# A change to a kernel

A Trainium2 kernel in raw Bass. Each change is traced through the code before it is run; then its result is given, and at the end why.

## The inputs

From the reference program:

~~~python
kernel_name = 'mk_flamingo_gated_d1_seqx_r4_b0d138'
~~~

The reference program's inputs, by name, type and shape:

~~~text
x: float32 [2, 512, 1024]
ctx_4096: float32 [2, 1024, 1024]
g_xattn: float32 [1]
g_ffn: float32 [1]
L0_xattn_x1_scale: float32 [1]
L0_xattn_x1_zp: float32 [1]
L0_xattn_x2_scale: float32 [1]
L0_xattn_x2_zp: float32 [1]
L0_ffn_gate_t: int32 [3584, 1024]
L0_ffn_up_t: int32 [3584, 1024]
L0_ffn_down_t: int32 [1024, 3584]
L0_ffn_gate_s: float32 [3584]
L0_ffn_up_s: float32 [3584]
L0_ffn_down_s: float32 [1024]
~~~

## The kernel

This version passes the check below.

~~~python
from contextlib import ExitStack
import concourse.bass as bass
from concourse import mybir
ALU = mybir.AluOpType
ACT = mybir.ActivationFunctionType
AX = mybir.AxisListType
F32 = mybir.dt.float32
F16 = mybir.dt.float16
I32 = mybir.dt.int32
RMAX = bass.bass_isa.ReduceOp.max
P = 128
HALF = 512
EPS = 1e-5
MAGIC = 1.5 * 2.0 ** 23
QMIN, QMAX, QMID = 0.0, 255.0, 128.0
XSCALE = 1024.0
SEED = float(0x5F3759DF)
def flamingo_block(nc, x, ctx_in, gu_t, down_t, gate_up_s, down_s,
                   scalars, out):
    B, S, H = x.shape
    FT = gu_t.shape[0]
    KT = H // P
    TT = S // P
    NH = H // HALF
    FX = 16
    U = 4
    assert B == 2 and TT == 4 and NH == 2 and S == HALF and FT % U == 0 and FX == TT * U
    N_X = [0, 0]
    N_G0 = N_X[0] + TT
    N_X[1] = N_G0 + FX
    N_G0B = N_X[1] + 1 + TT
    N_D0 = N_G0B + FT - FX
    N_G1 = N_D0 + TT
    N_D1 = N_G1 + FT
    POOL_LO = 2
    POOL_SUM = 4
    N_SUM = KT - POOL_SUM
    A_SLOTS = ((0, 0), (0, 1), (1, 0), (2, 0))
    x_rows = x.rearrange("b (t p) h -> (b t) p h", p=P)
    out_rows = out.rearrange("b (t p) h -> (b t) p h", p=P)
    ctx_rows = ctx_in.rearrange("b (k p) n -> b k p n", p=P)
    with ExitStack() as stack:
        def sb(name, shape, dt):
            return stack.enter_context(nc.sbuf_tensor(name, shape, dt))
        def sem(name):
            return stack.enter_context(nc.semaphore(name))
        ps = stack.enter_context(nc.psum_tensor("ps", [P, 4, 2, HALF], F32))
        ps_all = ps[:, :, :, :].rearrange("p s h n -> p (s h n)")
        ps16 = ps_all.bitcast(F16).rearrange("p (s h n) -> p s h n", s=4, h=2)
        hid = sb("hid", [P, FT, 2, HALF], F16)
        down = sb("down", [P, FT, H], F16)
        ring = sb("ring", [P, 2, 2, KT, P], F16)
        xT = sb("xT", [P, KT, 2, S], F16)
        x1 = sb("x1", [P, B * TT, H], F32)
        gu_stage = sb("gu_stage", [P, 2, 2 * H], I32)
        down_stage = sb("down_stage", [P, H], I32)
        silu = sb("silu", [P, 2, HALF], F32)
        hfull = sb("hfull", [P, 2, HALF], F32)
        down_scale = sb("down_scale", [P, H], F32)
        dtmp = sb("dtmp", [P, 2, HALF], F32)
        q_sum, pool_sum = (dtmp[:, j, :].bitcast(F16) for j in range(2))
        hid_tail = hid[:, FX:FT, :, :].rearrange("p f a n -> p (f a n)")
        q_ctx = hid_tail[:, 0:KT * H].rearrange("p (k n) -> p k n", k=KT)
        aT = hid_tail[:, KT * H:KT * H + KT * S].rearrange("p (k n) -> p k n", k=KT)
        down_head = down[:, 0:FX, :].rearrange("p f n -> p (f n)").bitcast(F32)
        ctx0_stage = down_head.rearrange("p (k n) -> p k n", k=KT)
        down_tail = down[:, FX:FT, :].rearrange("p f n -> p (f n)")
        a_q = down_tail[:, 0:TT * H].rearrange("p (t n) -> p t n", t=TT)
        tail32 = down_tail[:, TT * H:].bitcast(F32).rearrange("p (c n) -> p c n", n=H)
        xq_tmp = tail32[:, 0, :]
        ctx1_stage = tail32[:, 2:4, :]
        xq_tmps0 = [tail32[:, t, :] for t in range(TT)]
        y0 = [ctx0_stage[:, t, :] for t in range(TT)]
        junk = [y0[:2], [tail32[:, 2, :], tail32[:, 3, :]]]
        y_own = silu[:, :, :].rearrange("p a n -> p (a n)")
        hl_own = hfull[:, :, :].rearrange("p a n -> p (a n)").bitcast(F16).rearrange("p (c n) -> p c n", c=2)
        hl0 = [down[:, 2 * (TT + t):2 * (TT + t) + 2, :] for t in range(TT)]
        ident = sb("ident", [P, P], F16)
        ones = sb("ones", [P, P], F16)
        c1_parts = sb("c1_parts", [P, 2, P], F16)
        scal = sb("scal", [P, 6], F32)
        S1, Z1, S2, Z2, GX, GF = (scal[:, j:j + 1] for j in range(6))
        der = sb("der", [P, 20], F32)
        (R1, R2, C1, C2, KC, CC, TX, TF, BND, POW, IPW, DSC, MG, MU, NG, NU, CCK, CC2) = (
            der[:, j:j + 1] for j in range(18))
        mm_in = der[:, 12:14]
        mm_out = sb("mm_out", [P, 2], F32)
        gus = sb("gus", [P, 2, FT], F32)
        gs_eff = sb("gs_eff", [P, FT], F32)
        us_eff = sb("us_eff", [P, FT], F32)
        stats = sb("stats", [P, TT, 2, 6], F32)
        meanvar = sb("meanvar", [P, TT, 2], F32)
        newton = sb("newton", [P, 3, TT], F32)
        ln1 = sb("ln1", [P, TT, 2], F32)
        ln2 = sb("ln2", [P, 3, B * TT], F32)
        x1_sum = sb("x1_sum", [P, B * TT], F32)
        rows = sb("rows", [P, TT], F32)
        rowc = sb("rowc", [P, TT], F32)
        consts_in = sem("consts_in")
        ffn_scale_in = sem("ffn_scale_in")
        x_in = [sem(f"x_in{t}") for t in range(B * TT)]
        x_half_in = sem("x_half_in")
        ctx0_in = [sem(f"ctx0_in{k}") for k in range(KT)]
        ctx1_in = [sem(f"ctx1_in{j}") for j in range(2)]
        gu_in = [sem(f"gu_in{j}") for j in range(2)]
        down_in = sem("down_in")
        out_done = sem("out_done")
        pool_step = sem("pool_step")
        ident_ready = sem("ident_ready")
        scale_max = sem("scale_max")
        dve_step = sem("dve_step")
        act_step = sem("act_step")
        consts_ready = sem("consts_ready")
        tanh_ready = sem("tanh_ready")
        maxes_ready = sem("maxes_ready")
        ln1_ready = sem("ln1_ready")
        xq_normed = sem("xq_normed")
        mean_ready = sem("mean_ready")
        squares_ready = sem("squares_ready")
        xq_affine = sem("xq_affine")
        a_ready = sem("a_ready")
        rows_ready = sem("rows_ready")
        ctx_affine = sem("ctx_affine")
        ctx_affine2 = sem("ctx_affine2")
        rowc_ready = sem("rowc_ready")
        x_ready = sem("x_ready")
        q_ready = sem("q_ready")
        aT_ready = sem("aT_ready")
        ctx_summed = sem("ctx_summed")
        pool_summed = sem("pool_summed")
        column_done = sem("column_done")
        a_turned = sem("a_turned")
        cross_done = sem("cross_done")
        y_ready = sem("y_ready")
        hi_ready = sem("hi_ready")
        lo_ready = sem("lo_ready")
        pool_lo_ready = sem("pool_lo_ready")
        y_turned = sem("y_turned")
        xT_hi = sem("xT_hi")
        xT_lo = sem("xT_lo")
        slot_free = sem("slot_free")
        gate_cast = sem("gate_cast")
        up_cast = sem("up_cast")
        down_cast = sem("down_cast")
        gate_done = sem("gate_done")
        up_done = sem("up_done")
        silu_ready = sem("silu_ready")
        hid_hi = sem("hid_hi")
        hid_lo = sem("hid_lo")
        down_done = sem("down_done")
        out_ready = sem("out_ready")
        block = stack.enter_context(nc.Block())
        @block.sync
        def _(sp):
            sp.dma_start(x1[:, 0, :], x_rows[0]).then_inc(x_in[0], 16)
            sp.dma_start(scal[:, :], scalars.partition_broadcast(P)).then_inc(consts_in, 16)
            for t in range(1, TT - 1):
                sp.dma_start(x1[:, t, :], x_rows[t]).then_inc(x_in[t], 16)
            for n, arrived in enumerate((x_in[TT - 1], x_half_in)):
                cols = slice(n * HALF, (n + 1) * HALF)
                sp.dma_start(x1[:, TT - 1, cols], x_rows[TT - 1][:, cols]).then_inc(arrived, 16)
            for k in range(KT):
                sp.dma_start(ctx0_stage[:, k, :], ctx_rows[0, k]).then_inc(ctx0_in[k], 16)
            sp.dma_start(gus[:, :, :], gate_up_s).then_inc(ffn_scale_in, 16)
            sp.dma_start(down_scale[:, :], down_s.partition_broadcast(P)).then_inc(ffn_scale_in, 16)
            for f in range(2):
                sp.dma_start(gu_stage[:, f, :], gu_t[f]).then_inc(gu_in[f], 16)
            for t in range(TT, 2 * TT):
                sp.dma_start(x1[:, t, :], x_rows[t]).then_inc(x_in[t], 16)
            def load_gu(count, f, j):
                sp.wait_ge(gate_cast, count - 1)
                sp.wait_ge(up_cast, count - 1)
                sp.dma_start(gu_stage[:, j % 2, :], gu_t[f]).then_inc(gu_in[j % 2], 16)
            def load_down(f, first=False):
                if not first:
                    sp.wait_ge(down_cast, f)
                sp.dma_start(down_stage[:, :], down_t[f]).then_inc(down_in, 16)
            def turn_a(i, first):
                for j in range(U):
                    if j < 2:
                        if not first:
                            sp.wait_ge(q_ready, KT + 2 * i + j - 1)
                        else:
                            sp.wait_ge(a_ready, TT)
                        sp.dma_start(ctx1_stage[:, j, :], ctx_rows[1, 2 * i + j]).then_inc(ctx1_in[j], 16)
                    load_down(i * U + j, first=first and j == 0)
                    load_gu(i * U + j + 3, i * U + j + 3, j + 1)
            load_gu(2, 2, 0)
            turn_a(0, True)
            with sp.Fori(1, FX // U) as i:
                turn_a(i, False)
            with sp.Fori(FX // U, FT // U - 1) as i:
                for j in range(U):
                    load_down(i * U + j)
                    load_gu(i * U + j + 3, i * U + j + 3, j + 1)
            for j in range(U):
                f = FT - U + j
                load_down(f)
                load_gu(f + 3, (f + 3) % FT, j + 1)
            with sp.Fori(0, FT // U - 1) as i:
                for j in range(U):
                    load_gu(i * U + j + 3 + FT, i * U + j + 3, j + 1)
            load_gu(2 * FT - 1, FT - 1, 1)
        @block.gpsimd
        def _(pool):
            nc.gpsimd.memset(ident[:, :], 0.0).then_inc(pool_step, 1)
            nc.gpsimd.memset(ones[:, :], 1.0).then_inc(ident_ready, 1)
            pool.wait_ge(pool_step, 1)
            nc.gpsimd.affine_select(out=ident[:, :], in_=ident[:, :], compare_op=ALU.not_equal, fill=1.0,
                                    base=0, pattern=[[-1, P]], channel_multiplier=1).then_inc(ident_ready, 1)
            pool.wait_ge(consts_ready, 1)
            for k in range(1, KT, 2):
                tile = ctx0_stage[:, k, :]
                pool.wait_ge(ctx0_in[k], 16)
                nc.gpsimd.tensor_scalar(tile, tile, R2, Z2, ALU.mult, ALU.add).then_inc(ctx_affine2, 1)
            for k in range(1, POOL_SUM):
                if k > 1:
                    pool.wait_ge(pool_summed, k - 1)
                pool.wait_ge(q_ready, k + 1)
                nc.gpsimd.tensor_tensor(pool_sum, q_ctx[:, 0, :] if k == 1 else pool_sum, q_ctx[:, k, :],
                                        ALU.add).then_inc(pool_summed, 1)
            pool.wait_ge(y_ready, POOL_LO + 1)
            pool.wait_ge(hi_ready, POOL_LO + 1)
            nc.gpsimd.tensor_tensor(hl0[POOL_LO][:, 1, :], y0[POOL_LO], hl0[POOL_LO][:, 0, :],
                                    ALU.subtract).then_inc(pool_lo_ready, 1)
            pool.wait_ge(maxes_ready, 2)
            nc.gpsimd.partition_all_reduce(mm_out[:, :], mm_in, P, RMAX).then_inc(scale_max, 1)
        @block.tensor
        def _(pe):
            def warm_up(n, slot):
                for _ in range(n):
                    pe.matmul(ps[:, slot, 1, 0:P], ones[:, :], ones[:, :], start=True, stop=True)
            def a_transposes(b, t, slot, bank):
                pe.wait_ge(a_ready, b * TT + t + 1)
                for k in range(KT):
                    mm = pe.transpose(ps16[:, slot, bank, k * P:(k + 1) * P],
                                      a_q[:, t, k * P:(k + 1) * P], ident[:, :])
                mm.then_inc(a_turned, 1)
            def cross_k(t, k, last=False):
                for n in range(NH):
                    mm = pe.matmul(ps[:, t, n, :], aT[:, k, t * P:(t + 1) * P],
                                   q_ctx[:, k, n * HALF:(n + 1) * HALF], start=(k == 0), stop=last)
                return mm
            def column_part(slot, alone=False):
                for part in range(2):
                    for n in range(NH):
                        mm = pe.matmul(ps[:, slot, n, :], c1_parts[:, part, :],
                                       q_sum[:, n * HALF:(n + 1) * HALF],
                                       start=(alone and part == 0), stop=(part == 1))
                return mm
            def cross0():
                pe.wait_ge(aT_ready, TT)
                for k in range(KT):
                    pe.wait_ge(q_ready, k + 1)
                    for t in range(TT - 1):
                        cross_k(t, k)
                for k in range(KT // 2):
                    cross_k(TT - 1, k)
                pe.wait_ge(consts_ready, 2)
                pe.wait_ge(ctx_summed, N_SUM)
                for t in range(TT - 1):
                    column_part(t).then_inc(cross_done, 1)
                for k in range(KT // 2, KT):
                    cross_k(TT - 1, k)
                column_part(TT - 1).then_inc(cross_done, 1)
            def cross1():
                pe.wait_ge(slot_free, N_X[1] - 2)
                a_transposes(1, TT - 1, 0, 1)
                pe.wait_ge(q_ready, 2 * KT - 1)
                for t in (1, 0, 2, 3):
                    if t == 0:
                        pe.wait_ge(aT_ready, 2 * TT)
                    pe.wait_ge(slot_free, N_X[1] - 3 + t if t < TT - 1 else N_X[1] + 1)
                    for k in range(KT):
                        if (t, k) == (1, KT - 1):
                            pe.wait_ge(q_ready, 2 * KT)
                        mm = cross_k(t, k, last=(k == KT - 1))
                    if t == 1:
                        pe.wait_ge(ctx_summed, N_SUM + KT)
                        pe.wait_ge(slot_free, N_X[1])
                        column_part(TT - 1, alone=True).then_inc(column_done, 1)
                    else:
                        mm.then_inc(cross_done, 2 if t == 0 else 1)
            def y_transposes(hl, slot):
                for part in range(2):
                    for k in range(KT):
                        mm = pe.transpose(ps16[:, slot, part, k * P:(k + 1) * P],
                                          hl[:, part, k * P:(k + 1) * P], ident[:, :])
                mm.then_inc(y_turned, 1)
            def gate_up_tokens(j, g, cols):
                for k in range(KT):
                    for part in range(2):
                        mm = pe.matmul(ps[:, j, g, cols], ring[:, j % 2, g, k, :], xT[:, k, part, cols],
                                       start=(k == 0 and part == 0), stop=(k == KT - 1 and part == 1))
                return mm
            def gate_up(count, before, j, row=None):
                pe.wait_ge(slot_free, before - 3)
                if row is not None:
                    a_transposes(1, row, j, 1)
                for g, cast, done in ((0, gate_cast, gate_done), (1, up_cast, up_done)):
                    pe.wait_ge(cast, count + 1)
                    if row is not None and g == 1:
                        pe.wait_ge(aT_ready, TT + row + 1)
                    gate_up_tokens(j, g, slice(0, S)).then_inc(done, 1)
            def down_tile(b, t, slot, freed, by_half=False, in_middle=None):
                pe.wait_ge(slot_free, freed)
                order = ([(f, part, n) for n in range(NH) for f in range(FT) for part in range(2)] if by_half
                         else [(f, part, n) for f in range(FT) for part in range(2) for n in range(NH)])
                for at, (f, part, n) in enumerate(order):
                    if (f, part, n) == (FT - 1, 0, 0):
                        pe.wait_ge(hid_lo, (b + 1) * FT)
                        pe.wait_ge(hid_hi, (b + 1) * FT)
                        pe.wait_ge(down_cast, FT)
                    if in_middle and (f, part, n) == (FT // 2, 0, 0):
                        in_middle()
                    mm = pe.matmul(ps[:, slot, n, :], hid[:, f, part, bass.ts(t, P)],
                                   down[:, f, n * HALF:(n + 1) * HALF],
                                   start=(f == 0 and part == 0), stop=(f == FT - 1 and part == 1))
                    if f == FT - 1 and part == 1:
                        mm.then_inc(down_done, 1)
            pe.wait_ge(ident_ready, 2)
            pe.wait_ge(x_half_in, 16)
            warm_up(64, TT - 1)
            pe.wait_ge(xq_normed, 1)
            warm_up(60, TT - 1)
            for t, (slot, bank) in enumerate(A_SLOTS):
                a_transposes(0, t, slot, bank)
                if t % 2:
                    warm_up(14, TT - 1)
            cross0()
            pe.wait_ge(slot_free, N_X[0] + 1)
            warm_up(70, 0)
            pe.wait_ge(squares_ready, TT)
            warm_up(60, 0)
            pe.wait_ge(y_ready, 1)
            warm_up(30, 0)
            def first_half(f):
                pe.wait_ge(xT_lo, TT // 2)
                pe.wait_ge(xT_hi, TT // 2)
                pe.wait_ge(gate_cast, f + 1)
                pe.wait_ge(up_cast, f + 1)
                for g in range(2):
                    gate_up_tokens(f, g, slice(0, S // 2))
            def turn_y0(t):
                pe.wait_ge(slot_free, N_X[0] + t + 1)
                if t == POOL_LO:
                    pe.wait_ge(pool_lo_ready, 1)
                else:
                    pe.wait_ge(lo_ready, t + 1 if t < POOL_LO else t)
                y_transposes(hl0[t], t)
            turn_y0(0)
            turn_y0(1)
            first_half(0)
            turn_y0(2)
            turn_y0(3)
            first_half(1)
            pe.wait_ge(xT_lo, TT)
            pe.wait_ge(xT_hi, TT)
            for f in range(2):
                for g, done in ((0, gate_done), (1, up_done)):
                    gate_up_tokens(f, g, slice(S // 2, S)).then_inc(done, 1)
            for f in range(2, U):
                gate_up(f, N_G0 + f, f)
            with pe.Fori(1, FX // U) as i:
                for j in range(U):
                    gate_up(i * U + j, N_G0 + i * U + j, j, row=i - 1 if j == 0 else None)
            cross1()
            with pe.Fori(FX // U, FT // U) as i:
                for j in range(U):
                    gate_up(i * U + j, N_G0B - FX + i * U + j, j)
            pe.wait_ge(hid_lo, FT - 1)
            pe.wait_ge(hid_hi, FT - 1)
            pe.wait_ge(down_cast, FT - 1)
            with pe.Fori(0, TT // 2) as i:
                for j in range(2):
                    def turn_y1():
                        pe.wait_ge(lo_ready, TT + 2 * i + j)
                        pe.wait_ge(xT_hi, 2 * i + j + TT - 1)
                        pe.wait_ge(xT_lo, 2 * i + j + TT - 1)
                        pe.wait_ge(slot_free, N_D0)
                        y_transposes(hl_own, 2 * j + 1)
                    down_tile(0, i * 2 + j, 2 * j, N_D0 + 2 * i + j - 1, in_middle=turn_y1)
            pe.wait_ge(slot_free, N_G1 - 1)
            pe.wait_ge(xT_lo, 2 * TT)
            pe.wait_ge(xT_hi, 2 * TT)
            with pe.Fori(0, FT // U) as i:
                for j in range(U):
                    if j == 2:
                        pe.wait_ge(slot_free, N_G1)
                    gate_up(FT + i * U + j, N_G1 + i * U + j, j)
            pe.wait_ge(hid_lo, 2 * FT - 1)
            pe.wait_ge(hid_hi, 2 * FT - 1)
            with pe.Fori(0, TT - 1) as t:
                down_tile(1, t, t, N_D1 + t - 3)
            down_tile(1, TT - 1, TT - 1, N_D1 + TT - 4, by_half=True)
        @block.scalar
        def _(act):
            def affine(dst, src, scale, bias):
                return nc.scalar.activation(dst, src, ACT.Identity, scale=scale, bias=bias)
            def rows_affine(b, t, tmp):
                act.wait_ge(xq_normed, b * TT + t + 1)
                affine(tmp, tmp, R1, Z1).then_inc(xq_affine, 1)
            def row_sums(b, t, tmp):
                act.wait_ge(a_ready, b * TT + t + 1)
                if not (isinstance(t, int) and b * TT + t == 0):
                    act.wait_ge(rows_ready, b * TT + t)
                nc.scalar.activation(tmp, a_q[:, t, :], ACT.Copy,
                                     accum_out=rows[:, t:t + 1] if isinstance(t, int) else rows[:, bass.ds(t, 1)]
                                     ).then_inc(rows_ready, 1)
            def ctx_aff(stage):
                affine(stage, stage, R2, Z2).then_inc(ctx_affine, 1)
            def row_part(b):
                act.wait_ge(rows_ready, (b + 1) * TT)
                affine(rowc[:, :], rows[:, :], CC2, CCK).then_inc(rowc_ready, 1)
                act.wait_ge(rowc_ready, b + 1)
                for t in range(TT):
                    row = x1[:, b * TT + t, :]
                    nc.scalar.activation(row, row, ACT.Identity, bias=rowc[:, t:t + 1]).then_inc(x_ready, 1)
            def squares(b):
                for t in range(TT):
                    T = b * TT + t
                    act.wait_ge(mean_ready, T + 1)
                    if t >= 2:
                        act.wait_ge(squares_ready, T - 1)
                    nc.scalar.activation(junk[b][t % 2], x1[:, T, :], ACT.Square, bias=ln2[:, 0, T:T + 1],
                                         accum_out=ln2[:, 1, T:T + 1]).then_inc(squares_ready, 1)
            def aT_copy(b, t, slot, bank):
                act.wait_ge(a_turned, b * TT + t + 1)
                nc.scalar.copy(aT[:, :, bass.ts(t, P)],
                               ps16[:, slot, bank, :].rearrange("p (k m) -> p k m", k=KT)).then_inc(aT_ready, 1)
            def high_part(n, y, hl):
                act.wait_ge(y_ready, n + 1)
                nc.scalar.copy(hl[:, 0, :], y).then_inc(hi_ready, 1)
            def xT_copy(n, t, slot):
                act.wait_ge(y_turned, n + 1)
                nc.scalar.copy(xT[:, :, 0, bass.ts(t, P)],
                               ps16[:, slot, 0, :].rearrange("p (k m) -> p k m", k=KT)).then_inc(xT_hi, 1)
            def store_row(t):
                for n in range(NH):
                    act.wait_ge(out_ready, NH * t + n + 1)
                    act.dma_start(out_rows[t][:, n * HALF:(n + 1) * HALF],
                                  x1[:, t, n * HALF:(n + 1) * HALF]).then_inc(out_done, 16)
            def cast_gate(count, j):
                act.wait_ge(gu_in[j % 2], 16 * (count // 2 + 1) if isinstance(count, int)
                            else (count - j % 2) * 8 + 16)
                nc.scalar.copy(ring[:, j % 2, 0, :, :].rearrange("p k m -> p (k m)"),
                               gu_stage[:, j % 2, 0:H]).then_inc(gate_cast, 1)
            def hidden_step(count, f, before, j, cast=True, before_hi=None):
                act.wait_ge(gate_done, count + 1)
                act.wait_ge(slot_free, before - 1)
                nc.scalar.activation(silu[:, j % 2, :], ps[:, j, 0, :], ACT.Silu,
                                     scale=gs_eff[:, bass.ds(f, 1)]).then_inc(silu_ready, 1)
                if cast:
                    cast_gate(count + 2, j)
                if before_hi:
                    before_hi()
                act.wait_ge(slot_free, before + 1)
                nc.scalar.copy(hid[:, f, 0, :], hfull[:, j % 2, :]).then_inc(hid_hi, 1)
            act.wait_ge(consts_in, 16)
            nc.scalar.activation(der[:, 6:8], scal[:, 4:6], ACT.Tanh).then_inc(tanh_ready, 1)
            act.wait_ge(consts_ready, 1)
            def ctx0_affine(k):
                act.wait_ge(ctx0_in[k], 16)
                ctx_aff(ctx0_stage[:, k, :])
            ctx0_affine(0)
            ctx0_affine(2)
            for t in range(TT):
                rows_affine(0, t, xq_tmps0[t])
            for t, (slot, bank) in enumerate(A_SLOTS):
                aT_copy(0, t, slot, bank)
            ctx0_affine(4)
            ctx0_affine(6)
            for t in range(TT):
                row_sums(0, t, xq_tmp)
            row_part(0)
            for f in range(2):
                cast_gate(f, f)
                nc.scalar.copy(ring[:, f, 1, :, :].rearrange("p k m -> p (k m)"),
                               gu_stage[:, f, H:2 * H]).then_inc(up_cast, 1)
            squares(0)
            for t in range(TT - 1):
                high_part(t, y0[t], hl0[t])
            for t in range(2):
                xT_copy(t, t, t)
            high_part(TT - 1, y0[TT - 1], hl0[TT - 1])
            for t in range(2, TT):
                xT_copy(t, t, t)
            act.wait_ge(consts_ready, 3)
            with act.Fori(0, FX // U) as i:
                for j in range(U):
                    hidden_step(i * U + j, i * U + j, N_G0 + i * U + j, j,
                                before_hi=(lambda: aT_copy(1, i, 0, 1)) if j == U - 1 else None)
                    if j == 0:
                        rows_affine(1, i, xq_tmp)
                    if j == 2:
                        row_sums(1, i, xq_tmp)
                    if j < 2:
                        act.wait_ge(ctx1_in[j], (i + 1) * 16)
                        ctx_aff(ctx1_stage[:, j, :])
            row_part(1)
            squares(1)
            with act.Fori(FX // U, FT // U) as i:
                for j in range(U):
                    hidden_step(i * U + j, i * U + j, N_G0B - FX + i * U + j, j)
            with act.Fori(0, TT // 2) as i:
                for j in range(2):
                    t = i * 2 + j
                    act.wait_ge(y_turned, t + TT)
                    high_part(t + TT, y_own, hl_own)
                    xT_copy(t + TT, t, 2 * j + 1)
                    store_row(t)
            with act.Fori(0, FT // U - 1) as i:
                for j in range(U):
                    hidden_step(FT + i * U + j, i * U + j, N_G1 + i * U + j, j)
            for j in range(U):
                f = FT - U + j
                hidden_step(FT + f, f, N_G1 + f, j, cast=j < U - 2)
            with act.Fori(TT, 2 * TT) as t:
                store_row(t)
            act.wait_ge(out_done, 16 * NH * B * TT)
        @block.vector
        def _(dve):
            chain = [0]
            def link(ins, base=None):
                chain[0] += 1
                ins.then_inc(dve_step, 1)
                dve.wait_ge(dve_step, chain[0] if base is None else base + chain[0])
            def step(ins):
                chain[0] += 1
                ins.then_inc(dve_step, 1)
            def settle():
                dve.wait_ge(dve_step, chain[0])
            V = nc.vector
            def inv_std(var, y):
                h = newton[:, 2, :]
                link(V.tensor_scalar(y.bitcast(I32), var.bitcast(I32), 1, None, ALU.logical_shift_right))
                link(V.tensor_scalar(y.bitcast(I32), y.bitcast(I32), -1.0, SEED, ALU.mult, ALU.add))
                for _ in range(3):
                    link(V.scalar_tensor_tensor(h, y, -0.5, y, ALU.mult, ALU.mult))
                    link(V.tensor_tensor(h, h, var, ALU.mult))
                    link(V.scalar_tensor_tensor(y, h, 1.5, y, ALU.add, ALU.mult))
            def row_stats(b, t):
                dve.wait_ge(x_in[b * TT + t], 16)
                V.bn_stats(stats[:, t, 0, :], x1[:, b * TT + t, 0:HALF])
                if (b, t) == (0, TT - 1):
                    dve.wait_ge(x_half_in, 16)
                step(V.bn_stats(stats[:, t, 1, :], x1[:, b * TT + t, HALF:H]))
            def first_stats():
                settle()
                for t in range(TT):
                    step(V.bn_aggr(meanvar[:, t, :], stats[:, t, :, :].rearrange("p a s -> p (a s)")))
                settle()
                link(V.tensor_scalar(newton[:, 0, :], meanvar[:, :, 1], EPS, None, ALU.add))
                inv_std(newton[:, 0, :], newton[:, 1, :])
                V.tensor_copy(ln1[:, :, 0], meanvar[:, :, 0])
                link(V.tensor_copy(ln1[:, :, 1], newton[:, 1, :]))
            def first_norm(b, t, tmp):
                V.tensor_scalar(tmp, x1[:, t + b * TT, :], ln1[:, t, 0:1], ln1[:, t, 1:2],
                                ALU.subtract, ALU.mult).then_inc(xq_normed, 1)
            def to_integers(tmp, dst, done):
                V.tensor_scalar(dst, tmp, MAGIC, -(MAGIC + QMID), ALU.add, ALU.add).then_inc(done, 1)
            def quantise(tmp, dst, done, base=None):
                link(V.tensor_scalar(tmp, tmp, QMIN, QMAX, ALU.max, ALU.min), base)
                to_integers(tmp, dst, done)
            def quantise_two(tmps, dsts, done):
                for tmp in tmps:
                    step(V.tensor_scalar(tmp, tmp, QMIN, QMAX, ALU.max, ALU.min))
                for j in range(2):
                    dve.wait_ge(dve_step, chain[0] - 1 + j)
                    to_integers(tmps[j], dsts[j], done)
            def add_ctx(n, a, b):
                V.tensor_tensor(q_sum, a, b, ALU.add).then_inc(ctx_summed, 1)
                dve.wait_ge(ctx_summed, n + 1)
            def residual(b):
                if b == 1:
                    dve.wait_ge(column_done, 1)
                    for t in range(TT):
                        dve.wait_ge(x_ready, TT + t + 1)
                        column = V.scalar_tensor_tensor(
                            x1[:, TT + t, :], ps[:, TT - 1, :, :].rearrange("p a n -> p (a n)"), CC,
                            x1[:, TT + t, :], ALU.mult, ALU.add)
                    column.then_inc(slot_free, 1)
                    dve.wait_ge(slot_free, N_X[1] + 1)
                for t in range(TT):
                    T = b * TT + t
                    dve.wait_ge(x_ready, T + 1)
                    dve.wait_ge(cross_done, T + 1)
                    V.scalar_tensor_tensor(x1[:, T, :], ps[:, t, :, :].rearrange("p a n -> p (a n)"), CC,
                                           x1[:, T, :], ALU.mult, ALU.add,
                                           accum_out=x1_sum[:, T:T + 1]).then_inc(slot_free, 1)
                    dve.wait_ge(slot_free, N_X[b] + b + 1 + t)
                    V.tensor_scalar(ln2[:, 0, T:T + 1], x1_sum[:, T:T + 1], -1.0 / H, None,
                                    ALU.mult).then_inc(mean_ready, 1)
                dve.wait_ge(squares_ready, (b + 1) * TT)
                mine = slice(b * TT, (b + 1) * TT)
                link(V.tensor_scalar(newton[:, 0, :], ln2[:, 1, mine], 1.0 / H, EPS, ALU.mult, ALU.add))
                inv_std(newton[:, 0, :], newton[:, 1, :])
                link(V.tensor_scalar(ln2[:, 2, mine], newton[:, 1, :], XSCALE, None, ALU.mult))
            def second_norm(n, y):
                V.tensor_scalar(y, x1[:, n, :], ln2[:, 0, bass.ds(n, 1)], ln2[:, 2, bass.ds(n, 1)],
                                ALU.add, ALU.mult).then_inc(y_ready, 1)
            def low_part(n, y, hl):
                dve.wait_ge(y_ready, n + 1)
                dve.wait_ge(hi_ready, n + 1)
                V.tensor_tensor(hl[:, 1, :], y, hl[:, 0, :], ALU.subtract).then_inc(lo_ready, 1)
            def xT_copy(n, t, slot):
                dve.wait_ge(y_turned, n + 1)
                V.tensor_copy(xT[:, :, 1, bass.ts(t, P)],
                              ps16[:, slot, 1, :].rearrange("p (k m) -> p k m", k=KT)).then_inc(xT_lo, 1)
            def cast_up(count, j):
                dve.wait_ge(gu_in[j % 2], 16 * (count // 2 + 1) if isinstance(count, int)
                            else (count - j % 2) * 8 + 16)
                V.tensor_copy(ring[:, j % 2, 1, :, :].rearrange("p k m -> p (k m)"),
                              gu_stage[:, j % 2, H:2 * H]).then_inc(up_cast, 1)
            def cast_down(f):
                dve.wait_ge(down_in, f * 16 + 16)
                V.tensor_copy(down[:, f, :], down_stage[:, :]).then_inc(down_cast, 1)
            def hidden_step(count, f, before, j, cast=True):
                dve.wait_ge(up_done, count + 1)
                dve.wait_ge(silu_ready, count + 1)
                V.scalar_tensor_tensor(hfull[:, j % 2, :], ps[:, j, 1, :], us_eff[:, bass.ds(f, 1)],
                                       silu[:, j % 2, :], ALU.mult, ALU.mult).then_inc(slot_free, 1)
                if cast:
                    cast_up(count + 2, j)
                dve.wait_ge(slot_free, before + 1)
                dve.wait_ge(hid_hi, count + 1)
                V.tensor_tensor(hid[:, f, 1, :], hfull[:, j % 2, :], hid[:, f, 0, :],
                                ALU.subtract).then_inc(hid_lo, 1)
            def finish(b, t, slot, base):
                for n in range(NH):
                    T, cols = t + b * TT, slice(n * HALF, (n + 1) * HALF)
                    dve.wait_ge(down_done, NH * T + n + 1)
                    ins = V.tensor_tensor(dtmp[:, n, :], ps[:, slot, n, :], down_scale[:, cols], ALU.mult)
                    if n == 0:
                        link(ins, base)
                    else:
                        ins.then_inc(slot_free, 1)
                        dve.wait_ge(slot_free, (N_D0 if b == 0 else N_D1) + t + 1)
                    V.tensor_tensor(x1[:, T, cols], dtmp[:, n, :], x1[:, T, cols], ALU.add).then_inc(out_ready, 1)
                dve.wait_ge(out_ready, NH * T + NH)
            dve.wait_ge(consts_in, 16)
            V.reciprocal(R1, S1)
            V.reciprocal(R2, S2)
            V.tensor_scalar(C1, Z1, -1.0, QMID, ALU.mult, ALU.add)
            link(V.tensor_scalar(C2, Z2, -1.0, QMID, ALU.mult, ALU.add))
            V.scalar_tensor_tensor(KC, C1, float(H), C2, ALU.mult, ALU.mult)
            dve.wait_ge(tanh_ready, 1)
            link(V.scalar_tensor_tensor(CC, TX, S1, S2, ALU.mult, ALU.mult))
            V.tensor_scalar(CC2, C2, CC, None, ALU.mult)
            V.tensor_scalar(CCK, KC, CC, None, ALU.mult).then_inc(consts_ready, 1)
            dve.wait_ge(ident_ready, 2)
            link(V.tensor_scalar(c1_parts[:, 0, :], ones[:, :], C1, None, ALU.mult))
            V.scalar_tensor_tensor(c1_parts[:, 1, :], ones[:, :], C1, c1_parts[:, 0, :], ALU.mult,
                                   ALU.subtract).then_inc(consts_ready, 1)
            for t in range(TT):
                row_stats(0, t)
            first_stats()
            for t in range(TT):
                first_norm(0, t, xq_tmps0[t])
            for t in range(0, TT, 2):
                dve.wait_ge(xq_affine, t + 2)
                quantise_two(xq_tmps0[t:t + 2], [a_q[:, t + j, :] for j in range(2)], a_ready)
            for k in range(0, KT, 2):
                dve.wait_ge(ctx_affine, k // 2 + 1)
                dve.wait_ge(ctx_affine2, k // 2 + 1)
                quantise_two([ctx0_stage[:, k + j, :] for j in range(2)], [q_ctx[:, k + j, :] for j in range(2)],
                             q_ready)
            dve.wait_ge(q_ready, KT)
            for n in range(N_SUM - 1):
                add_ctx(n, q_ctx[:, POOL_SUM, :] if n == 0 else q_sum, q_ctx[:, POOL_SUM + n + 1, :])
            dve.wait_ge(pool_summed, POOL_SUM - 1)
            add_ctx(N_SUM - 1, q_sum, pool_sum)
            residual(0)
            second_norm(0, y0[0])
            second_norm(1, y0[1])
            second_norm(2, y0[2])
            low_part(0, y0[0], hl0[0])
            low_part(1, y0[1], hl0[1])
            second_norm(3, y0[3])
            xT_copy(0, 0, 0)
            xT_copy(1, 1, 1)
            dve.wait_ge(ffn_scale_in, 16 * 2)
            V.tensor_reduce(MG, gus[:, 0, :], AX.X, ALU.max)
            V.tensor_reduce(MU, gus[:, 1, :], AX.X, ALU.max)
            V.tensor_reduce(NG, gus[:, 0, :], AX.X, ALU.min)
            link(V.tensor_reduce(NU, gus[:, 1, :], AX.X, ALU.min))
            V.scalar_tensor_tensor(MG, NG, -1.0, MG, ALU.mult, ALU.max).then_inc(maxes_ready, 1)
            V.scalar_tensor_tensor(MU, NU, -1.0, MU, ALU.mult, ALU.max).then_inc(maxes_ready, 1)
            V.tensor_scalar(gs_eff[:, :], gus[:, 0, :], 1.0 / XSCALE, None, ALU.mult).then_inc(consts_ready, 1)
            low_part(3, y0[3], hl0[3])
            dve.wait_ge(scale_max, 1)
            link(V.scalar_tensor_tensor(BND, mm_out[:, 0:1], float(H) * H, mm_out[:, 1:2], ALU.mult, ALU.mult))
            link(V.tensor_scalar(BND, BND, 1e-30, None, ALU.max))
            link(V.tensor_scalar(IPW.bitcast(I32), BND.bitcast(I32), 0x7F800000, None, ALU.bitwise_and))
            link(V.reciprocal(POW, IPW))
            V.tensor_scalar(POW, POW, 2.0 ** 14, None, ALU.mult)
            link(V.tensor_scalar(IPW, IPW, 2.0 ** -14, None, ALU.mult))
            V.tensor_scalar(us_eff[:, :], gus[:, 1, :], POW, 1.0 / XSCALE, ALU.mult, ALU.mult)
            link(V.tensor_scalar(DSC, TF, IPW, None, ALU.mult))
            link(V.tensor_scalar(down_scale[:, :], down_scale[:, :], DSC, None, ALU.mult))
            link(V.memset(q_sum, 0.0))
            row_stats(1, 0)
            xT_copy(2, 2, 2)
            xT_copy(3, 3, 3)
            for t in range(1, TT):
                row_stats(1, t)
            first_stats()
            base, chain[0] = chain[0], 0
            PER = 3
            with dve.Fori(0, FX // U) as i:
                for j in range(U):
                    hidden_step(i * U + j, i * U + j, N_G0 + i * U + j, j)
                    cast_down(i * U + j)
                    if j == 0:
                        dve.wait_ge(rows_ready, i + TT)
                        first_norm(1, i, xq_tmp)
                    if j == 1:
                        dve.wait_ge(xq_affine, i + TT + 1)
                        quantise(xq_tmp, a_q[:, i, :], a_ready, i * PER + base)
                    if j in (1, 2):
                        k = 2 * i + j - 1
                        dve.wait_ge(ctx_affine, k + KT // 2 + 1)
                        quantise(ctx1_stage[:, j - 1, :], q_ctx[:, k, :], q_ready, i * PER + base)
                        dve.wait_ge(q_ready, k + KT + 1)
                        add_ctx(k + N_SUM, q_sum, q_ctx[:, k, :])
            assert chain[0] == PER, chain[0]
            chain[0] = base + (FX // U) * PER
            residual(1)
            with dve.Fori(FX // U, FT // U) as i:
                for j in range(U):
                    hidden_step(i * U + j, i * U + j, N_G0B - FX + i * U + j, j)
                    cast_down(i * U + j)
            base, chain[0] = chain[0], 0
            with dve.Fori(0, TT // 2) as i:
                for j in range(2):
                    t = i * 2 + j
                    dve.wait_ge(lo_ready, t + TT - 1)
                    dve.wait_ge(hi_ready, t + TT)
                    if j == 0:
                        dve.wait_ge(hid_hi, FT)
                        dve.wait_ge(hid_lo, FT)
                    second_norm(t + TT, y_own)
                    low_part(t + TT, y_own, hl_own)
                    xT_copy(t + TT, t, 2 * j + 1)
                    finish(0, t, 2 * j, base + 2 * i)
            base, chain[0] = base + TT, 0
            with dve.Fori(0, FT // U - 1) as i:
                for j in range(U):
                    hidden_step(FT + i * U + j, i * U + j, N_G1 + i * U + j, j)
            for j in range(U):
                f = FT - U + j
                hidden_step(FT + f, f, N_G1 + f, j, cast=j < U - 2)
            with dve.Fori(0, TT) as t:
                finish(1, t, t, base + t)
def kernel(**inputs):
    import numpy as np
    import concourse.bacc as bacc
    from concourse.bass_utils import run_bass_kernel_spmd
    P = 128
    get = {k: np.asarray(v) for k, v in inputs.items()}
    gate_t, up_t, down_t = (get[f"L0_ffn_{n}_t"] for n in ("gate", "up", "down"))
    FF, H = gate_t.shape
    FT, KT = FF // P, H // P
    def by_tile(w):
        return w.reshape(FT, P, KT, P).transpose(0, 3, 2, 1).reshape(FT, P, 1, KT * P)
    arrays = {
        "x": get["x"],
        "ctx": get["ctx_4096"],
        "gate_up": np.concatenate([by_tile(gate_t), by_tile(up_t)], axis=2).reshape(FT, P, 2 * KT * P),
        "down": down_t.T.reshape(FT, P, H),
        "gate_up_s": np.stack([get[f"L0_ffn_{n}_s"].reshape(FT, P).T for n in ("gate", "up")], axis=1),
        "down_s": get["L0_ffn_down_s"],
        "scalars": np.concatenate([get[n] for n in (
            "L0_xattn_x1_scale", "L0_xattn_x1_zp", "L0_xattn_x2_scale", "L0_xattn_x2_zp", "g_xattn", "g_ffn")]),
    }
    arrays = {k: np.ascontiguousarray(v) for k, v in arrays.items()}
    nc = bacc.Bacc("TRN2", target_bir_lowering=False, num_devices=1)
    args = [nc.dram_tensor(f"in_{k}", v.shape, mybir.dt.from_np(v.dtype), kind="ExternalInput").ap()
            for k, v in arrays.items()]
    out = nc.dram_tensor("out", arrays["x"].shape, F32, kind="ExternalOutput").ap()
    flamingo_block(nc, *args, out)
    return run_bass_kernel_spmd(nc, [{f"in_{k}": v for k, v in arrays.items()}], core_ids=[0]).results[0]["out"]
~~~

## The check

Each version is built for the chip and then run in the instruction-level simulator with its race detector on. The run must end, and the outputs must be finite and agree with the reference within bounds. A version can fail by a data race, a semaphore race, a deadlock, NaN or inf, wrong values, a read of memory that it has not written, or a refusal by the build. The simulator fills memory that was never written with NaN and refuses most reads of bytes that still belong to an earlier tile.

## Change 1, to the kernel above

~~~diff
--- before.py
+++ after.py
@@ -254,13 +254,11 @@
                     pe.wait_ge(q_ready, k + 1)
                     for t in range(TT - 1):
                         cross_k(t, k)
-                for k in range(KT // 2):
-                    cross_k(TT - 1, k)
                 pe.wait_ge(consts_ready, 2)
                 pe.wait_ge(ctx_summed, N_SUM)
                 for t in range(TT - 1):
                     column_part(t).then_inc(cross_done, 1)
-                for k in range(KT // 2, KT):
+                for k in range(KT):
                     cross_k(TT - 1, k)
                 column_part(TT - 1).then_inc(cross_done, 1)
             def cross1():
@@ -329,9 +327,7 @@
                     warm_up(14, TT - 1)
             cross0()
             pe.wait_ge(slot_free, N_X[0] + 1)
-            warm_up(70, 0)
-            pe.wait_ge(squares_ready, TT)
-            warm_up(60, 0)
+            warm_up(50, 0)
             pe.wait_ge(y_ready, 1)
             warm_up(30, 0)
             def first_half(f):
@@ -351,9 +347,9 @@
             turn_y0(0)
             turn_y0(1)
             first_half(0)
+            first_half(1)
             turn_y0(2)
             turn_y0(3)
-            first_half(1)
             pe.wait_ge(xT_lo, TT)
             pe.wait_ge(xT_hi, TT)
             for f in range(2):
@@ -478,13 +474,11 @@
                 nc.scalar.copy(ring[:, f, 1, :, :].rearrange("p k m -> p (k m)"),
                                gu_stage[:, f, H:2 * H]).then_inc(up_cast, 1)
             squares(0)
-            for t in range(TT - 1):
-                high_part(t, y0[t], hl0[t])
-            for t in range(2):
-                xT_copy(t, t, t)
-            high_part(TT - 1, y0[TT - 1], hl0[TT - 1])
-            for t in range(2, TT):
-                xT_copy(t, t, t)
+            for first in range(0, TT, 2):
+                for t in range(first, first + 2):
+                    high_part(t, y0[t], hl0[t])
+                for t in range(first, first + 2):
+                    xT_copy(t, t, t)
             act.wait_ge(consts_ready, 3)
             with act.Fori(0, FX // U) as i:
                 for j in range(U):
@@ -531,8 +525,8 @@
             def settle():
                 dve.wait_ge(dve_step, chain[0])
             V = nc.vector
-            def inv_std(var, y):
-                h = newton[:, 2, :]
+            def inv_std(cols):
+                var, y, h = (newton[:, j, cols] for j in range(3))
                 link(V.tensor_scalar(y.bitcast(I32), var.bitcast(I32), 1, None, ALU.logical_shift_right))
                 link(V.tensor_scalar(y.bitcast(I32), y.bitcast(I32), -1.0, SEED, ALU.mult, ALU.add))
                 for _ in range(3):
@@ -551,7 +545,7 @@
                     step(V.bn_aggr(meanvar[:, t, :], stats[:, t, :, :].rearrange("p a s -> p (a s)")))
                 settle()
                 link(V.tensor_scalar(newton[:, 0, :], meanvar[:, :, 1], EPS, None, ALU.add))
-                inv_std(newton[:, 0, :], newton[:, 1, :])
+                inv_std(slice(0, TT))
                 V.tensor_copy(ln1[:, :, 0], meanvar[:, :, 0])
                 link(V.tensor_copy(ln1[:, :, 1], newton[:, 1, :]))
             def first_norm(b, t, tmp):
@@ -571,31 +565,31 @@
             def add_ctx(n, a, b):
                 V.tensor_tensor(q_sum, a, b, ALU.add).then_inc(ctx_summed, 1)
                 dve.wait_ge(ctx_summed, n + 1)
-            def residual(b):
-                if b == 1:
-                    dve.wait_ge(column_done, 1)
-                    for t in range(TT):
-                        dve.wait_ge(x_ready, TT + t + 1)
-                        column = V.scalar_tensor_tensor(
-                            x1[:, TT + t, :], ps[:, TT - 1, :, :].rearrange("p a n -> p (a n)"), CC,
-                            x1[:, TT + t, :], ALU.mult, ALU.add)
-                    column.then_inc(slot_free, 1)
-                    dve.wait_ge(slot_free, N_X[1] + 1)
+            def residual(b, t):
+                T = b * TT + t
+                dve.wait_ge(x_ready, T + 1)
+                dve.wait_ge(cross_done, T + 1)
+                V.scalar_tensor_tensor(x1[:, T, :], ps[:, t, :, :].rearrange("p a n -> p (a n)"), CC,
+                                       x1[:, T, :], ALU.mult, ALU.add,
+                                       accum_out=x1_sum[:, T:T + 1]).then_inc(slot_free, 1)
+                dve.wait_ge(slot_free, N_X[b] + b + 1 + t)
+                V.tensor_scalar(ln2[:, 0, T:T + 1], x1_sum[:, T:T + 1], -1.0 / H, None,
+                                ALU.mult).then_inc(mean_ready, 1)
+            def column_residual():
+                dve.wait_ge(column_done, 1)
                 for t in range(TT):
-                    T = b * TT + t
-                    dve.wait_ge(x_ready, T + 1)
-                    dve.wait_ge(cross_done, T + 1)
-                    V.scalar_tensor_tensor(x1[:, T, :], ps[:, t, :, :].rearrange("p a n -> p (a n)"), CC,
-                                           x1[:, T, :], ALU.mult, ALU.add,
-                                           accum_out=x1_sum[:, T:T + 1]).then_inc(slot_free, 1)
-                    dve.wait_ge(slot_free, N_X[b] + b + 1 + t)
-                    V.tensor_scalar(ln2[:, 0, T:T + 1], x1_sum[:, T:T + 1], -1.0 / H, None,
-                                    ALU.mult).then_inc(mean_ready, 1)
-                dve.wait_ge(squares_ready, (b + 1) * TT)
-                mine = slice(b * TT, (b + 1) * TT)
-                link(V.tensor_scalar(newton[:, 0, :], ln2[:, 1, mine], 1.0 / H, EPS, ALU.mult, ALU.add))
-                inv_std(newton[:, 0, :], newton[:, 1, :])
-                link(V.tensor_scalar(ln2[:, 2, mine], newton[:, 1, :], XSCALE, None, ALU.mult))
+                    dve.wait_ge(x_ready, TT + t + 1)
+                    column = V.scalar_tensor_tensor(
+                        x1[:, TT + t, :], ps[:, TT - 1, :, :].rearrange("p a n -> p (a n)"), CC,
+                        x1[:, TT + t, :], ALU.mult, ALU.add)
+                column.then_inc(slot_free, 1)
+                dve.wait_ge(slot_free, N_X[1] + 1)
+            def second_stats(b, first, end):
+                cols, mine = slice(first, end), slice(b * TT + first, b * TT + end)
+                dve.wait_ge(squares_ready, b * TT + end)
+                link(V.tensor_scalar(newton[:, 0, cols], ln2[:, 1, mine], 1.0 / H, EPS, ALU.mult, ALU.add))
+                inv_std(cols)
+                link(V.tensor_scalar(ln2[:, 2, mine], newton[:, 1, cols], XSCALE, None, ALU.mult))
             def second_norm(n, y):
                 V.tensor_scalar(y, x1[:, n, :], ln2[:, 0, bass.ds(n, 1)], ln2[:, 2, bass.ds(n, 1)],
                                 ALU.add, ALU.mult).then_inc(y_ready, 1)
@@ -670,15 +664,19 @@
                 add_ctx(n, q_ctx[:, POOL_SUM, :] if n == 0 else q_sum, q_ctx[:, POOL_SUM + n + 1, :])
             dve.wait_ge(pool_summed, POOL_SUM - 1)
             add_ctx(N_SUM - 1, q_sum, pool_sum)
-            residual(0)
+            for t in range(TT - 1):
+                residual(0, t)
+            second_stats(0, 0, 2)
+            residual(0, TT - 1)
             second_norm(0, y0[0])
             second_norm(1, y0[1])
-            second_norm(2, y0[2])
             low_part(0, y0[0], hl0[0])
             low_part(1, y0[1], hl0[1])
-            second_norm(3, y0[3])
             xT_copy(0, 0, 0)
             xT_copy(1, 1, 1)
+            second_stats(0, 2, TT)
+            second_norm(2, y0[2])
+            second_norm(3, y0[3])
             dve.wait_ge(ffn_scale_in, 16 * 2)
             V.tensor_reduce(MG, gus[:, 0, :], AX.X, ALU.max)
             V.tensor_reduce(MU, gus[:, 1, :], AX.X, ALU.max)
@@ -725,7 +723,10 @@
                         add_ctx(k + N_SUM, q_sum, q_ctx[:, k, :])
             assert chain[0] == PER, chain[0]
             chain[0] = base + (FX // U) * PER
-            residual(1)
+            column_residual()
+            for t in range(TT):
+                residual(1, t)
+            second_stats(1, 0, TT)
             with dve.Fori(FX // U, FT // U) as i:
                 for j in range(U):
                     hidden_step(i * U + j, i * U + j, N_G0B - FX + i * U + j, j)
~~~

### Trace

1. The hunks, in order.
- `cross0`: all eight `cross_k(TT - 1, k)` now come after the column parts of slots 0 to 2. Touches PSUM slot 3, `cross_done`.
- PE after `cross0`: `warm_up(70, 0)`, the wait `squares_ready >= TT` and `warm_up(60, 0)` become `warm_up(50, 0)`. Touches PSUM slot 0, bank 1.
- PE: `first_half(1)` moves before `turn_y0(2)`. Touches slots 1, 2, 3, xT columns 0:256, ring 1.
- ACT: high parts and xT copies go in pairs: high 0,1; xT 0,1; high 2,3; xT 2,3.
- DVE `inv_std(cols)`: column slices of `newton`; `first_stats` passes 0:4.
- DVE: `residual(b)` is split into `residual(b, t)`, `column_residual()` and `second_stats(b, first, end)`.
- DVE batch 0: residual 0,1,2; stats 0:2; residual 3; norms 0,1; low 0,1; xT 0,1; stats 2:4; norms 2,3.
- DVE batch 1: column, residuals 0..3, stats 0:4.

2. `cross0`. Does slot 3 still begin its group properly? `start=(k == 0)` now falls at the first matmul on each bank of slot 3, after `column_part(2)`, and `column_part(TT - 1)` follows with start False, so it adds. The earlier users of slot 3 are `warm_up(..., TT - 1)` on the same queue, and the Trainium skill states that matmuls start and complete in program order. `q_ready >= 8` was waited in the loop over k. `cross_done` reaches 1, 2, 3, then 4 for slot 3, and `residual(0, 3)` waits for 4. This closes.

3. Warm-up on slot 0. `pe.wait_ge(slot_free, N_X[0] + 1)` is 1, signalled by the read of slot 0 in `residual(0, 0)`. DVE then reads slots 1, 2, 3, which are other banks. `turn_y0(0)` overwrites slot 0 from the same queue. The warm-up itself reads only `ones`. The dropped wait on `squares_ready` guarded no PE operand: squares write `junk`, which PE never reads. Closed for PE.

4. `first_half(1)` before `turn_y0(2)`. It writes `ps[:, 1, g, 0:256]`. Has slot 1 been drained? `first_half` waits `xT_lo >= 2` and `xT_hi >= 2`; both copies of tile 1 out of slot 1 are then done, and xT columns 0:256 are written. `gate_cast >= 2` and `up_cast >= 2` come from ACT's loop ahead of `squares(0)`. Nothing else writes slot 1 before the second-half matmuls. The later `start` of the second half clears bits in the bank, but the first half's sums are complete by then. Closed.

5. Could the new order deadlock? Take each engine in turn.
- DVE norms 0,1 raise `y_ready` to 2; ACT high 0,1 raise `hi_ready` to 2; DVE low 0,1 raise `lo_ready` to 2.
- PE turns 0,1, and `y_turned` is 2; ACT and DVE copy xT 0,1, and both counts are 2.
- DVE then does stats 2:4 and norms 2,3, `y_ready` 4. ACT high 2,3 give `hi_ready` 4. Pool waits for 3 and 3, then gives `pool_lo_ready`.
- PE `turn_y0(2)` passes; DVE `low_part(3)` gives `lo_ready` 3, which `turn_y0(3)` waits for. Pool's reduce waits `maxes_ready` 2, raised before DVE waits `scale_max`.
- `second_stats(0, 0, 2)` needs `squares_ready` 2: ACT squares 0,1 need `mean_ready` 1 and 2, given by residuals 0,1.
No cycle.

6. `inv_std` slices. `second_stats(0, 0, 2)` writes newton columns 0:2 and the later call 2:4. Each step is a `link`, with a wait. `ln2[:, 2, mine]` is linked before the norms. `ln2[:, 0, T]` is covered for the norms by squares that read it after `mean_ready`: T 0,1 by `squares_ready` 2, T 2,3 by 4. `residual(0, 3)` writes x1 tile 3 and x1_sum column 3, disjoint from columns 0 and 1. Closed.

7. Squares' scratch. Where does ACT put the squares? `junk = [y0[:2], ...]` and `nc.scalar.activation(junk[b][t % 2], x1[:, T, :], ACT.Square, ...)`. For batch 0:
- t=0 writes y0[0], t=1 writes y0[1];
- t=2 writes y0[0], after `mean_ready >= 3` and `squares_ready >= 1`;
- t=3 writes y0[1], after `mean_ready >= 4` and `squares_ready >= 2`.
DVE writes the same tiles in `second_norm(0, y0[0])` and `second_norm(1, y0[1])`. What orders them against squares 2 and 3? The old `residual(0)` ended in `dve.wait_ge(squares_ready, (b + 1) * TT)`, which is 4, ahead of every norm. Now the wait before norms 0,1 is `dve.wait_ge(squares_ready, b * TT + end)` with end=2, so 2. The wait for 4 is in `second_stats(0, 2, TT)`, after both norms.

8. Is there some indirect order? Between stats 0:2 and norm 0, DVE waits only in `residual(0, 3)`: `x_ready >= 4`, raised by `row_part(0)` before any square; `cross_done >= 4`, raised by PE, which waits on no square; and `slot_free >= 4`, its own. None implies that square 2 or 3 is complete. In the other direction, square 3 waits for `mean_ready` 4, raised by DVE directly before norm 0; nothing makes it wait for norm 1 or norm 1 wait for it. So square 3's write of y0[1] and norm 1's write of y0[1] are unordered. Since square 3 cannot start before `mean_ready` 4, and norms 0 and 1 follow with no wait, the two are close in time too. Square 2 against norm 0 on y0[0] has the same gap, with more time in between.

9. Does a later point repair it? `high_part(0)` on ACT waits `y_ready >= 1` and sits behind the squares, but that orders ACT's read after norm 0, not the square's write against norm 0. If the square lands last, y holds squares in place of the normalised row. The finding stands: write against write in SBUF.

10. Batch 1. `junk[1]` lies in `tail32`, while its norms go to `y_own`. `second_stats(1, 0, TT)` waits 8. `column_residual` keeps the increment to N_X[1]+1, and `residual(1, t)` waits N_X[1]+2+t, the same counts as before. Closed. The `q_sum` memset comes after `cross_done` 4, which covers PE's last read of it. Closed.

11. Weighing. PSUM use, counts and wait cycles all close. The one fault is that the wait for `squares_ready` was weakened from 4 to 2 while squares 2 and 3 still use y0[0] and y0[1] as scratch. It is present on every schedule as a missing order, and the race detector should report it before values are compared. Wrong values would be the secondary result. The forecast is a data race on y0[0] or y0[1] between ACT's Square and DVE's second norm.

Verdict before the run: it fails with a data race (chance of passing: 3 in 100).

### Result

The version failed with a data race.

~~~text
RaceCondition: Single-core race (core 0)
WRITE(down) without proper synchronization with prior op WRITE(down) which is Activation instruction #29, but this WRITE is only synchronized with Activation instructions through #28.
Prior Instruction I-3282 : ACT Activation wait:S[squares_ready]>=1 out=[dt.float32@down_set:[[14336, 128], [1, 1024]], dt.float32@ln2_set+10:[[24, 128], [1, 1]]] in=[dt.float32@x1_set+2048:[[8192, 128], [1, 1024]], dt.float32@ln2_set+2:[[24, 128], [1, 1]], 1, 0] func=ActivationFunctionType.Square  update:S[squares_ready]++1
Current Instruction I-4006 : DVE TensorScalarPtr out=[dt.float32@down_set:[[14336, 128], [1, 1024]]] in=[dt.float32@x1_set:[[8192, 128], [1, 1024]], dt.float32@ln2_set:[[24, 128], [1, 1]], dt.float32@ln2_set+16:[[24, 128], [1, 1]]] op0=AluOpType.add reverse0=False op1=AluOpType.mult reverse1=False apply_transpose=False is_tensor_scalar_addr=False is_scalar_tensor_tensor=False is_tensor_tensor_scan=False negate_second_output=False  update:S[y_ready]++1
~~~

## Trying a fix

Steps 7 and 8 found it. I-3282 is batch 0's third Square (`squares_ready>=1`, `ln2` offset 10), whose junk is `y0[0]`, column 0 of `down`; I-4006 is `second_norm(0, y0[0])`, ordered only through #28, Square two. Separate junk for squares 2 and 3 keeps the early norms.

~~~diff
--- before.py
+++ after.py
@@ -72,5 +72,5 @@
         xq_tmps0 = [tail32[:, t, :] for t in range(TT)]
         y0 = [ctx0_stage[:, t, :] for t in range(TT)]
-        junk = [y0[:2], [tail32[:, 2, :], tail32[:, 3, :]]]
+        junk = [y0, [tail32[:, 2, :], tail32[:, 3, :]]]
         y_own = silu[:, :, :].rearrange("p a n -> p (a n)")
         hl_own = hfull[:, :, :].rearrange("p a n -> p (a n)").bitcast(F16).rearrange("p (c n) -> p c n", c=2)
@@ -419,5 +419,5 @@
                     if t >= 2:
                         act.wait_ge(squares_ready, T - 1)
-                    nc.scalar.activation(junk[b][t % 2], x1[:, T, :], ACT.Square, bias=ln2[:, 0, T:T + 1],
+                    nc.scalar.activation(junk[b][t % len(junk[b])], x1[:, T, :], ACT.Square, bias=ln2[:, 0, T:T + 1],
                                          accum_out=ln2[:, 1, T:T + 1]).then_inc(squares_ready, 1)
             def aT_copy(b, t, slot, bank):
~~~

Square t now writes `y0[t]`: norms 0 and 1 follow `squares_ready` 2, norms 2 and 3 follow 4. The new risk is the older contents of `y0[2]` and `y0[3]`, context tiles 2 and 3; DVE's wait for `q_ready` 8 precedes every `mean_ready`, so their readers are done. Batch 1 keeps its two scratch tiles, and no count or allocation changes. A second fault hidden behind the race remains possible, but the split statistics and PE order recount cleanly. Chance of passing: 93 in 100.

The patched version passed the check.

The pass confirms that the reported race is gone. Activation #28 is the Square of `t=1`, which is square 1 in the trace's numbering. It proves no hunk by itself, and the patched version was not run on a chip. The patch cures the fault: it adds no wait and keeps the early statistics and norms. In batch 0 the wait under `if t >= 2:` now guards no reused scratch and could be dropped there. A wait for all four squares before the first norms would also serve, but those norms could then no longer overlap squares 2 and 3. The variant with a wait for all four squares was not run.

## Why change 1 failed

The deciding rule is in the Trainium skill's big-picture page: engines run in parallel, and unsynchronised access to the same memory is a real hazard. Before the change, `dve.wait_ge(squares_ready, (b + 1) * TT)` held every norm of the batch behind all its squares, scratch writes included. A chip can be harmed, since a square that lands after a norm corrupts y (not run).

The trace in hindsight. The forecast was right. Steps 7 and 8 decided it, and they hold. The result confirms the pair of square 2 and norm 0, which step 8 gave second place. Its other pair, square 3 and norm 1 on `y0[1]`, is not in the message, which names one pair. The patched version does not have it, because square 3 now writes `y0[3]`.

To carry over. When one wait for all of a batch is split into waits for parts, list the scratch outputs of the instructions it covered as well as their results, and check that no later part still writes a buffer that the earlier wait is taken to release, unless something else orders the two uses.
